# A change to a kernel

A Trainium2 kernel in Tile. Each change is traced through the code before it is run; then its result is given, and at the end why.

## The kernel

This version passes the check below.

~~~python
from contextlib import ExitStack
import concourse.bass as bass
import concourse.tile as tile
from concourse import mybir
from concourse.masks import make_identity
from concourse._compat import with_exitstack
F32 = mybir.dt.float32
I32 = mybir.dt.int32
AF = mybir.ActivationFunctionType
ALU = mybir.AluOpType
AX = mybir.AxisListType
P = 128
GROUPS = 32
EPS = 1e-5
HEADS0, D0 = 4, 64
HEADS1, D1 = 8, 32
TB = 512
DEN_MAX = 1e25
RDEN_MAX = 1e20
class Later:
    def __init__(self):
        self.queue = []
    def after(self, steps, fn):
        self.queue.append([steps, fn])
    def tick(self):
        due = []
        for q in self.queue:
            q[0] -= 1
        due = [q for q in self.queue if q[0] <= 0]
        self.queue = [q for q in self.queue if q[0] > 0]
        for _, fn in due:
            fn()
    def flush(self):
        while self.queue:
            self.tick()
@with_exitstack
def kernel_body(
    ctx: ExitStack,
    tc: tile.TileContext,
    x: bass.AP,
    w_proj: bass.AP,
    b_proj: bass.AP,
    w_out: bass.AP,
    b_out: bass.AP,
    gn1_w: bass.AP,
    gn1_b: bass.AP,
    gn2_w: bass.AP,
    gn2_b: bass.AP,
    qkv_wT: bass.AP,
    proj_wT: bass.AP,
    proj_b: bass.AP,
    phys_bias: bass.AP,
    mlp_w1T: bass.AP,
    mlp_b1: bass.AP,
    mlp_w2T: bass.AP,
    mlp_b2: bass.AP,
    out: bass.AP,
):
    nc = tc.nc
    B, C, S = x.shape
    HID = mlp_w1T.shape[1]
    CC = C // P
    SB = S // P
    NT = S // TB
    HC = HID // P
    GSZ = C // GROUPS
    const = ctx.enter_context(tc.tile_pool(name="const", bufs=1))
    wp = const.tile([P, CC, 3, HEADS0, D0], F32, name="wp")
    for t in (1, 0, 2):
        for cc in range(CC):
            nc.scalar.dma_start(
                wp[:, cc, t],
                w_proj[cc * P : (cc + 1) * P, :].rearrange(
                    "p (h t d) -> p t h d", t=3, d=D0
                )[:, t],
            )
    bp = b_proj.rearrange("(g i t d) -> i t d g", i=2, t=3, d=D0)
    bqk = const.tile([P, 2, HEADS0 // 2], F32, name="bqk")
    for i in range(2):
        for t in range(2):
            nc.gpsimd.dma_start(bqk[i * D0 : (i + 1) * D0, t, :], bp[i, t])
    bv = const.tile([P, HEADS0, D0], F32, name="bv")
    nc.gpsimd.dma_start(
        bv,
        b_proj.rearrange("(h t d) -> t h d", t=3, d=D0)[2].partition_broadcast(P),
    )
    pb = const.tile([P, HEADS1], F32, name="pb")
    nc.gpsimd.dma_start(pb, phys_bias.partition_broadcast(P))
    def load_vec(v, n, name):
        t = const.tile([P, n], F32, name=name)
        nc.gpsimd.dma_start(t, v.rearrange("(c p) -> p c", p=P))
        return t
    bo = load_vec(b_out, CC, "bo")
    g1w = load_vec(gn1_w, CC, "g1w")
    g1b = load_vec(gn1_b, CC, "g1b")
    g2w = load_vec(gn2_w, CC, "g2w")
    g2b = load_vec(gn2_b, CC, "g2b")
    pjb = load_vec(proj_b, CC, "pjb")
    m1b = load_vec(mlp_b1, HC, "m1b")
    m2b = load_vec(mlp_b2, CC, "m2b")
    def load_mat(w, name):
        k, n = w.shape
        t = const.tile([P, k // P, n], F32, name=name)
        nc.scalar.dma_start(t, w.rearrange("(c p) n -> p c n", p=P))
        return t
    wo = load_mat(w_out, "wo")
    wq = load_mat(qkv_wT, "wq")
    wpj = load_mat(proj_wT, "wpj")
    w1 = load_mat(mlp_w1T, "w1")
    w2 = load_mat(mlp_w2T, "w2")
    ident = const.tile([P, P], F32, name="ident")
    make_identity(nc, ident)
    gind = const.tile([P, P // GSZ], F32, name="gind")
    nc.vector.tensor_reduce(
        gind, ident.rearrange("p (g j) -> p g j", j=GSZ), AX.X, ALU.add
    )
    gavg = const.tile([P, P // GSZ, GSZ], F32, name="gavg")
    nc.vector.tensor_scalar(
        gavg,
        gind.unsqueeze(2).to_broadcast([P, P // GSZ, GSZ]),
        1.0 / GSZ,
        None,
        ALU.mult,
    )
    gavg = gavg.rearrange("p g j -> p (g j)")
    mhalf = const.tile([P, CC], F32, name="mhalf")
    nc.gpsimd.memset(mhalf, -0.5)
    ones = const.tile([P, D0], F32, name="ones")
    nc.gpsimd.memset(ones, 1.0)
    ebias = const.tile([P, HEADS1], F32, name="ebias")
    nc.scalar.activation(ebias, pb, AF.Exp)
    eones = const.tile([P, HEADS1, D1], F32, name="eones")
    nc.vector.tensor_copy(eones, ebias.unsqueeze(2).to_broadcast([P, HEADS1, D1]))
    in_range = const.tile([P, 1], I32, name="in_range")
    with ExitStack() as first:
        first_pass(
            first, tc, x, out,
            dict(
                wp=wp, bqk=bqk, bv=bv, pb=pb, bo=bo, g1w=g1w, g1b=g1b, g2w=g2w,
                g2b=g2b, pjb=pjb, m1b=m1b, m2b=m2b, wo=wo, wq=wq, wpj=wpj, w1=w1,
                w2=w2, ident=ident, gavg=gavg, mhalf=mhalf, ones=ones, eones=eones,
                in_range=in_range,
            ),
        )
    good = nc.values_load(in_range[0:1, 0:1], min_val=0, max_val=1)
    with tc.If(good == 0):
        with ExitStack() as again:
            general_pass(
                again, tc, x, out,
                dict(
                    wp=wp, bqk=bqk, bv=bv, pb=pb, bo=bo, g1w=g1w, g1b=g1b, g2w=g2w,
                    g2b=g2b, pjb=pjb, m1b=m1b, m2b=m2b, wo=wo, wq=wq, wpj=wpj, w1=w1,
                    w2=w2, ident=ident, gavg=gavg, mhalf=mhalf,
                ),
            )
def first_pass(ctx, tc, x, out, k):
    nc = tc.nc
    B, C, S = x.shape
    CC, SB, NT = C // P, S // P, S // TB
    HC = k["w1"].shape[2] // P
    later = Later()
    act = ctx.enter_context(tc.tile_pool(name="act", bufs=1))
    work = ctx.enter_context(tc.tile_pool(name="work", bufs=2))
    small = ctx.enter_context(tc.tile_pool(name="small", bufs=4))
    ps_s = ctx.enter_context(
        tc.tile_pool(name="ps_s", bufs=3, space=bass.MemoryType.PSUM)
    )
    ps_a = ctx.enter_context(
        tc.tile_pool(name="ps_a", bufs=2, space=bass.MemoryType.PSUM)
    )
    def wide(name):
        return ps_s.tile([P, 2, TB], F32, tag="s", name=name)
    def bank(name):
        return ps_a.tile([P, TB], F32, tag="acc", name=name)
    blocks = 2 * B * NT * CC
    dsum = act.tile([P, blocks], F32, name="dsum")
    rsum = act.tile([P, blocks], F32, name="rsum")
    block = iter(range(blocks))
    def load_x(b):
        t = act.tile([P, CC, S], F32, tag="x", name=f"x_{b}", bufs=3)
        for cc in range(CC):
            nc.sync.dma_start(t[:, cc, :], x[b, cc * P : (cc + 1) * P, :])
        return t
    def attention(layer, b, D, qT, kT, v_of, ones_of, scale, project):
        key = f"{layer}_{b}"
        G = P // D
        pairs = G // 2
        kbs = 2 // pairs
        items = [(t, c) for t in range(NT) for c in range(CC)]
        steps = SB // kbs
        res = act.tile([P, CC, S], F32, tag="res", name=f"res_{key}")
        accs, held, sums = {}, {}, {}
        pending = None
        def scores(i, j):
            t, c = items[i]
            es = []
            for kb in range(j * kbs, (j + 1) * kbs):
                s = [wide(f"s_{key}_{i}_{kb}_{n}") for n in range(pairs)]
                for g in range(G):
                    nc.tensor.matmul(
                        s[g // 2][:, g % 2, :],
                        kT[g * D : (g + 1) * D, c, kb * P : (kb + 1) * P],
                        qT[g * D : (g + 1) * D, c, t * TB : (t + 1) * TB],
                        start=True,
                        stop=True,
                    )
                for n in range(pairs):
                    e = work.tile(
                        [P, 2, TB], F32, tag="e", name=f"e_{key}_{i}_{kb}_{n}", bufs=7
                    )
                    nc.scalar.activation(e, s[n], AF.Exp, scale=scale)
                    es.append((kb, n, e))
            return i, j, es
        def weigh(i, j, es):
            t, c = items[i]
            if j == 0:
                accs[i] = bank(f"acc_{key}_{i}")
            for kb, n, e in es:
                for m in range(2):
                    g = 2 * n + m
                    nc.tensor.matmul(
                        accs[i][g * D : (g + 1) * D, :],
                        v_of(c * G + g, kb),
                        e[:, m, :],
                        start=(kb == 0),
                        stop=(kb == SB - 1),
                    )
            for kb, n, e in es:
                if kb == 0:
                    held[i, n] = e
                    continue
                if kb == 1:
                    sums[i, n] = work.tile(
                        [P, 2, TB], F32, tag="es", name=f"es_{key}_{i}_{n}", bufs=4
                    )
                nc.vector.tensor_add(
                    sums[i, n], held.pop((i, n)) if kb == 1 else sums[i, n], e
                )
            if j == steps - 1:
                r = res[:, c, t * TB : (t + 1) * TB]
                nc.scalar.copy(r, accs.pop(i))
                later.after(1, lambda: normalise(i, r))
        def normalise(i, r):
            t, c = items[i]
            den = bank(f"den_{key}_{i}")
            for g in range(G):
                nc.tensor.matmul(
                    den[g * D : (g + 1) * D, :],
                    ones_of(c * G + g),
                    sums[i, g // 2][:, g % 2, :],
                    start=True,
                    stop=True,
                )
            rden = work.tile([P, TB], F32, tag="rden", name=f"rden_{key}_{i}", bufs=2)
            at = next(block)
            nc.vector.reciprocal(rden, den)
            for src, dst in ((den, dsum), (rden, rsum)):
                copy = work.tile([P, TB], F32, tag="copy", name=f"copy_{key}_{i}", bufs=1)
                nc.scalar.activation(
                    copy, src, AF.Identity, accum_out=dst[:, at : at + 1]
                )
            nc.vector.tensor_mul(r, r, rden)
            if c == CC - 1:
                later.after(2, lambda: project(t, res))
        for i in range(len(items)):
            for j in range(steps):
                now = scores(i, j)
                if pending:
                    weigh(*pending)
                pending = now
                yield
        weigh(*pending)
        yield
    def out_proj(key, w, nk, src, bias, xs, t, stats):
        ps = wide(f"{key}_{t}")
        for co in range(CC):
            for kc in range(nk):
                nc.tensor.matmul(
                    ps[:, co, :],
                    w[:, kc, co * P : (co + 1) * P],
                    src(kc),
                    start=(kc == 0),
                    stop=(kc == nk - 1),
                )
        for co in range(CC):
            y = xs[:, co, t * TB : (t + 1) * TB]
            nc.vector.scalar_tensor_tensor(
                y, ps[:, co, :], bias[:, co : co + 1], y, ALU.add, ALU.add
            )
            if stats is not None:
                nc.vector.bn_stats(stats[:, co, t, :], y)
    def group_norm(key, src, stats, gw, gb, y):
        st = {}
        def means():
            mv = small.tile([P, CC, 2], F32, tag="mv", name=f"mv_{key}")
            for cc in range(CC):
                nc.vector.bn_aggr(mv[:, cc, :], stats[:, cc].rearrange("p t k -> p (t k)"))
            mean_c = small.tile([P, CC], F32, tag="mean_c", name=f"mean_c_{key}")
            nc.vector.tensor_copy(mean_c, mv[:, :, 0])
            st.update(mv=mv, mean_c=mean_c)
            later.after(1, variances)
        def variances():
            ps = bank(f"gm_{key}")
            nc.tensor.matmul(ps[:, :CC], k["gavg"], st["mean_c"], start=True, stop=True)
            mean = small.tile([P, CC], F32, tag="mean", name=f"mean_{key}")
            nc.vector.tensor_copy(mean, ps[:, :CC])
            dv = small.tile([P, CC], F32, tag="dv", name=f"dv_{key}")
            nc.vector.tensor_sub(dv, st["mean_c"], mean)
            sq = small.tile([P, CC], F32, tag="sq", name=f"sq_{key}")
            nc.vector.tensor_mul(sq, dv, dv)
            tv = small.tile([P, CC], F32, tag="tv", name=f"tv_{key}")
            nc.vector.tensor_add(tv, sq, st["mv"][:, :, 1])
            st.update(mean=mean, tv=tv)
            later.after(1, apply)
        def apply():
            ps = bank(f"gv_{key}")
            nc.tensor.matmul(ps[:, :CC], k["gavg"], st["tv"], start=True, stop=True)
            ve = small.tile([P, CC], F32, tag="ve", name=f"ve_{key}")
            nc.vector.tensor_scalar(ve, ps[:, :CC], EPS, None, ALU.add)
            rstd = small.tile([P, CC], F32, tag="rstd", name=f"rstd_{key}")
            nc.gpsimd.tensor_tensor(rstd, ve, k["mhalf"], ALU.pow)
            a = small.tile([P, CC], F32, tag="ga", name=f"ga_{key}")
            nc.vector.tensor_mul(a, rstd, gw)
            ma = small.tile([P, CC], F32, tag="gma", name=f"gma_{key}")
            nc.vector.tensor_mul(ma, st["mean"], a)
            c = small.tile([P, CC], F32, tag="gc", name=f"gc_{key}")
            nc.vector.tensor_sub(c, gb, ma)
            for t in range(NT):
                sl = slice(t * TB, (t + 1) * TB)
                for cc in range(CC):
                    nc.vector.tensor_scalar(
                        y[:, cc, sl], src[:, cc, sl],
                        a[:, cc : cc + 1], c[:, cc : cc + 1], ALU.mult, ALU.add,
                    )
        means()
    def qkv(key, D, src, weights, b_qk, b_v, v_op, qT, kT, v_dst):
        def qk(ch, which, dst):
            ps = wide(f"qk_{key}_{ch}_{which}")
            for t in range(NT):
                for cc in range(CC):
                    nc.tensor.matmul(
                        ps[:, t, :],
                        weights(cc, which)[:, ch * P : (ch + 1) * P],
                        src[:, cc, t * TB : (t + 1) * TB],
                        start=(cc == 0),
                        stop=(cc == CC - 1),
                    )
            d = dst[:, ch, :].rearrange("p (t s) -> p t s", t=NT)
            if b_qk is None:
                nc.scalar.copy(d, ps)
            else:
                nc.scalar.activation(
                    d, ps, AF.Identity, bias=b_qk[:, which, ch : ch + 1]
                )
        def v(half):
            ps = wide(f"v_{key}_{half}")
            n = SB // 2
            for i in range(n):
                sb = half * n + i
                o = ps[:, i // 2, (i % 2) * C : (i % 2 + 1) * C]
                for cc in range(CC):
                    nc.tensor.matmul(
                        o,
                        src[:, cc, sb * P : (sb + 1) * P],
                        weights(cc, 2),
                        start=(cc == 0),
                        stop=(cc == CC - 1),
                    )
            H = C // D
            nc.vector.tensor_tensor(
                v_dst[:, half * n : (half + 1) * n],
                ps.rearrange("p a (b h d) -> p (a b) h d", b=2, d=D),
                b_v.unsqueeze(1).to_broadcast([P, n, H, D]),
                v_op,
            )
        qk(0, 1, kT)
        yield
        qk(0, 0, qT)
        yield
        v(0)
        yield
        v(1)
        yield
        for ch in range(1, CC):
            qk(ch, 1, kT)
            yield
            qk(ch, 0, qT)
            yield
    def qkv_0(b, xb):
        q = act.tile([P, CC, S], F32, tag="q0", name=f"q0_{b}")
        kk = act.tile([P, CC, S], F32, tag="k0", name=f"k0_{b}")
        v = act.tile([P, SB, HEADS0, D0], F32, tag="v0", name=f"v0_{b}")
        return (q, kk, v), qkv(
            f"a{b}", D0, xb,
            lambda cc, which: k["wp"][:, cc, which].rearrange("p h d -> p (h d)"),
            k["bqk"], k["bv"], ALU.add, q, kk, v,
        )
    def qkv_1(b, xn):
        q = act.tile([P, CC, S], F32, tag="q1", name=f"q1_{b}")
        kk = act.tile([P, CC, S], F32, tag="k1", name=f"k1_{b}")
        v = act.tile([P, SB, HEADS1, D1], F32, tag="v1", name=f"v1_{b}")
        return (q, kk, v), qkv(
            f"b{b}", D1, xn,
            lambda cc, which: k["wq"][:, cc, which * C : (which + 1) * C],
            None, k["eones"], ALU.mult, q, kk, v,
        )
    def attention_0(b, qkv_tiles, xb, norm):
        q, kk, v = qkv_tiles
        stats = small.tile([P, CC, NT, 6], F32, tag="st0", name=f"st0_{b}", bufs=2)
        def project(t, res):
            out_proj(
                f"o{b}", k["wo"], CC,
                lambda kc: res[:, kc, t * TB : (t + 1) * TB],
                k["bo"], xb, t, stats,
            )
            if t == NT - 1:
                norm(stats)
        return attention(
            "a", b, D0, q, kk, lambda h, kb: v[:, kb, h], lambda h: k["ones"],
            float(D0) ** -0.5, project,
        )
    def attention_1(b, qkv_tiles, xb, norm):
        q, kk, v = qkv_tiles
        stats = small.tile([P, CC, NT, 6], F32, tag="st1", name=f"st1_{b}", bufs=2)
        def project(t, res):
            out_proj(
                f"j{b}", k["wpj"], CC,
                lambda kc: res[:, kc, t * TB : (t + 1) * TB],
                k["pjb"], xb, t, stats,
            )
            if t == NT - 1:
                norm(stats)
        return attention(
            "b", b, D1, q, kk, lambda h, kb: v[:, kb, h], lambda h: k["eones"][:, h],
            float(D1) ** -0.5, project,
        )
    def mlp(b, xb, hn):
        gs = {}
        def hidden(t):
            for hp in range(HC // 2):
                ps = wide(f"m1_{b}_{t}_{hp}")
                for n in range(2):
                    hc = 2 * hp + n
                    for cc in range(CC):
                        nc.tensor.matmul(
                            ps[:, n, :],
                            k["w1"][:, cc, hc * P : (hc + 1) * P],
                            hn[:, cc, t * TB : (t + 1) * TB],
                            start=(cc == 0),
                            stop=(cc == CC - 1),
                        )
                    g = work.tile([P, TB], F32, tag="g", name=f"g_{b}_{t}_{hc}", bufs=9)
                    nc.scalar.activation(
                        g, ps[:, n, :], AF.Gelu, bias=k["m1b"][:, hc : hc + 1]
                    )
                    gs[t, hc] = g
        def reduce(t, co, half):
            n = TB // 2
            ps = wide(f"m2_{b}_{t}_{co}_{half}")[:, 0, :n]
            for hc in range(HC):
                nc.tensor.matmul(
                    ps,
                    k["w2"][:, hc, co * P : (co + 1) * P],
                    gs[t, hc][:, half * n : (half + 1) * n],
                    start=(hc == 0),
                    stop=(hc == HC - 1),
                )
            y = xb[:, co, t * TB + half * n : t * TB + (half + 1) * n]
            nc.vector.scalar_tensor_tensor(
                y, ps, k["m2b"][:, co : co + 1], y, ALU.add, ALU.add
            )
            if half:
                nc.sync.dma_start(
                    out[b, co * P : (co + 1) * P, t * TB : (t + 1) * TB],
                    xb[:, co, t * TB : (t + 1) * TB],
                )
        pieces = []
        for t in range(NT):
            pieces.append(lambda t=t: hidden(t))
            for co in range(CC):
                for half in range(2):
                    pieces.append(lambda t=t, co=co, half=half: reduce(t, co, half))
        return pieces
    def run(stage, fill=None):
        for n, _ in enumerate(stage):
            later.tick()
            for piece in (fill or {}).get(n, ()):
                piece()
    def normed(name):
        return act.tile([P, CC, S], F32, tag="gn", name=name, bufs=2)
    FILL = (1, 2, 6, 9, 12, 15, 16, 20, 23, 27)
    xs = {0: load_x(0)}
    tiles0, stage = qkv_0(0, xs[0])
    run(stage)
    pieces = []
    for b in range(B):
        if b + 1 < B:
            xs[b + 1] = load_x(b + 1)
        xn = normed(f"xn_{b}")
        run(
            attention_0(
                b, tiles0, xs[b],
                lambda st, b=b, xn=xn: group_norm(
                    f"g{b}", xs[b], st, k["g1w"], k["g1b"], xn
                ),
            )
        )
        if b + 1 < B:
            tiles0, stage = qkv_0(b + 1, xs[b + 1])
            run(stage)
        else:
            for piece in pieces[:5]:
                piece()
                later.tick()
            pieces = pieces[5:]
        later.flush()
        tiles1, stage = qkv_1(b, xn)
        run(stage)
        hn = normed(f"hn_{b}")
        run(
            attention_1(
                b, tiles1, xs[b],
                lambda st, b=b, hn=hn: group_norm(
                    f"h{b}", xs[b], st, k["g2w"], k["g2b"], hn
                ),
            ),
            {at: [piece] for at, piece in zip(FILL, pieces)},
        )
        pieces = mlp(b, xs[b], hn)
    later.flush()
    for piece in pieces:
        piece()
    ok = small.tile([P, 2], F32, name="ok", bufs=1)
    for j, (what, most) in enumerate(((dsum, DEN_MAX), (rsum, RDEN_MAX))):
        top = small.tile([P, 1], F32, tag="top", name=f"top_{j}")
        nc.vector.tensor_reduce(top, what, AX.X, ALU.add)
        nc.vector.tensor_scalar(ok[:, j : j + 1], top, most, None, ALU.is_le)
    both = small.tile([P, 1], F32, name="both", bufs=1)
    nc.vector.tensor_mul(both, ok[:, 0:1], ok[:, 1:2])
    row = bank("ok_row")
    nc.tensor.transpose(row[0:1, :P], both, k["ident"])
    least = small.tile([P, 1], F32, name="least", bufs=1)
    nc.vector.tensor_reduce(least[0:1], row[0:1, :P], AX.X, ALU.min)
    nc.vector.tensor_copy(k["in_range"][0:1], least[0:1])
def general_pass(ctx, tc, x, out, k):
    nc = tc.nc
    B, C, S = x.shape
    CC, SB, NT, QT = C // P, S // P, S // TB, TB // P
    HC = k["w1"].shape[2] // P
    act = ctx.enter_context(tc.tile_pool(name="g_act", bufs=1))
    work = ctx.enter_context(tc.tile_pool(name="g_work", bufs=2))
    small = ctx.enter_context(tc.tile_pool(name="g_small", bufs=2))
    ps_s = ctx.enter_context(
        tc.tile_pool(name="g_ps_s", bufs=2, space=bass.MemoryType.PSUM)
    )
    ps_m = ctx.enter_context(
        tc.tile_pool(name="g_ps_m", bufs=4, space=bass.MemoryType.PSUM)
    )
    pbs = small.tile([P, HEADS1], F32, name="pbs", bufs=1)
    nc.vector.tensor_scalar(pbs, k["pb"], float(D1) ** 0.5, None, ALU.mult)
    def mm_tile(name):
        return ps_m.tile([P, TB], F32, tag="mm", name=name)
    def attention(key, H, D, qA, kA, vA, scale, bias, resT):
        nb = H // qA.shape[1]
        per = P // D
        for t in range(NT):
            tb = slice(t * TB, (t + 1) * TB)
            for h in range(H):
                lo, sl = (h % nb) * 64, h // nb
                nm = small.tile([P, QT], F32, tag="nm", name=f"nm_{key}_{t}_{h}")
                for j in range(QT):
                    qb = t * QT + j
                    s = ps_s.tile([P, NT, TB], F32, tag="s", name=f"m_{key}_{t}_{h}_{j}")
                    for u in range(NT):
                        nc.tensor.matmul(
                            s[:, u, :],
                            qA[lo : lo + D, sl, qb * P : (qb + 1) * P],
                            kA[lo : lo + D, sl, u * TB : (u + 1) * TB],
                            start=True,
                            stop=True,
                        )
                    nc.vector.tensor_reduce(
                        nm[:, j : j + 1], s, AX.XY, ALU.max, negate=True
                    )
                row = mm_tile(f"row_{key}_{t}_{h}")
                for j in range(QT):
                    nc.tensor.transpose(
                        row[0:1, j * P : (j + 1) * P], nm[:, j : j + 1], k["ident"]
                    )
                d = qA[lo + D : lo + D + 1, sl, tb]
                if bias is None:
                    nc.vector.tensor_copy(d, row[0:1, :])
                else:
                    nc.vector.tensor_scalar(
                        d, row[0:1, :], pbs[0:1, h : h + 1], None, ALU.subtract
                    )
                acc = mm_tile(f"acc_{key}_{t}_{h}")
                for kb in range(SB):
                    s = ps_s.tile([P, NT, TB], F32, tag="s", name=f"w_{key}_{t}_{h}_{kb}")
                    nc.tensor.matmul(
                        s[:, 0, :],
                        kA[lo : lo + D + 1, sl, kb * P : (kb + 1) * P],
                        qA[lo : lo + D + 1, sl, tb],
                        start=True,
                        stop=True,
                    )
                    e = work.tile([P, TB], F32, tag="e", name=f"e_{key}_{t}_{h}_{kb}")
                    nc.scalar.activation(
                        e, s[:, 0, :], AF.Exp, scale=scale,
                        bias=0.0 if bias is None else bias[:, h : h + 1],
                    )
                    nc.tensor.matmul(
                        acc[: 2 * D, :],
                        vA[:, kb, h].rearrange("p o d -> p (o d)"),
                        e,
                        start=(kb == 0),
                        stop=(kb == SB - 1),
                    )
                rden = work.tile([P, TB], F32, tag="rden", name=f"rden_{key}_{t}_{h}")
                nc.vector.reciprocal(rden[:D, :], acc[D : 2 * D, :])
                r0 = (h % per) * D
                nc.vector.tensor_mul(
                    resT[r0 : r0 + D, h // per, tb], acc[:D, :], rden[:D, :]
                )
    def out_proj(key, w, nk, src, bias, xs, t, stats):
        for co in range(CC):
            ps = mm_tile(f"{key}_{t}_{co}")
            for kc in range(nk):
                nc.tensor.matmul(
                    ps,
                    w[:, kc, co * P : (co + 1) * P],
                    src(kc),
                    start=(kc == 0),
                    stop=(kc == nk - 1),
                )
            y = xs[:, co, t * TB : (t + 1) * TB]
            nc.vector.scalar_tensor_tensor(
                y, ps, bias[:, co : co + 1], y, ALU.add, ALU.add
            )
            if stats is not None:
                nc.vector.bn_stats(stats[:, co, t, :], y)
    def group_norm(key, src, stats, gw, gb):
        def tiny(name):
            return small.tile([P, CC], F32, tag=name, name=f"{name}_{key}")
        mv = small.tile([P, CC, 2], F32, tag="mv", name=f"mv_{key}")
        for cc in range(CC):
            nc.vector.bn_aggr(mv[:, cc, :], stats[:, cc].rearrange("p t k -> p (t k)"))
        mean_c, mean, dv, sq, tv = (tiny(n) for n in ("mean_c", "mean", "dv", "sq", "tv"))
        ve, rstd, a, ma, c = (tiny(n) for n in ("ve", "rstd", "a", "ma", "c"))
        nc.vector.tensor_copy(mean_c, mv[:, :, 0])
        ps = mm_tile(f"gm_{key}")
        nc.tensor.matmul(ps[:, :CC], k["gavg"], mean_c, start=True, stop=True)
        nc.vector.tensor_copy(mean, ps[:, :CC])
        nc.vector.tensor_sub(dv, mean_c, mean)
        nc.vector.tensor_mul(sq, dv, dv)
        nc.vector.tensor_add(tv, sq, mv[:, :, 1])
        ps2 = mm_tile(f"gv_{key}")
        nc.tensor.matmul(ps2[:, :CC], k["gavg"], tv, start=True, stop=True)
        nc.vector.tensor_scalar(ve, ps2[:, :CC], EPS, None, ALU.add)
        nc.gpsimd.tensor_tensor(rstd, ve, k["mhalf"], ALU.pow)
        nc.vector.tensor_mul(a, rstd, gw)
        nc.vector.tensor_mul(ma, mean, a)
        nc.vector.tensor_sub(c, gb, ma)
        y = act.tile([P, CC, S], F32, tag="gn", name=f"gn_{key}")
        for cc in range(CC):
            nc.vector.tensor_scalar(
                y[:, cc, :], src[:, cc, :],
                a[:, cc : cc + 1], c[:, cc : cc + 1], ALU.mult, ALU.add,
            )
        return y
    def qkv(key, H, D, src, weights, b_qk, b_v):
        nb, per = (1, 2) if D == 64 else (2, 4)
        qA = act.tile([P, H // nb, S], F32, tag="qA", name=f"qA_{key}")
        kA = act.tile([P, H // nb, S], F32, tag="kA", name=f"kA_{key}")
        vA = act.tile([P, SB, H, 2, D], F32, tag="vA", name=f"vA_{key}")
        for i in range(nb):
            nc.gpsimd.memset(kA[i * 64 + D : i * 64 + D + 1], 1.0)
        nc.gpsimd.memset(vA[:, :, :, 1, :], 1.0)
        for ch in range(CC):
            for which, dst in ((0, qA), (1, kA)):
                for t in range(NT):
                    ps = mm_tile(f"qk_{key}_{ch}_{which}_{t}")
                    for cc in range(CC):
                        nc.tensor.matmul(
                            ps,
                            weights(cc, which)[:, ch * P : (ch + 1) * P],
                            src[:, cc, t * TB : (t + 1) * TB],
                            start=(cc == 0),
                            stop=(cc == CC - 1),
                        )
                    for i in range(per):
                        h = ch * per + i
                        lo = (h % nb) * 64
                        d = dst[lo : lo + D, h // nb, t * TB : (t + 1) * TB]
                        p = ps[i * D : (i + 1) * D, :]
                        if b_qk is None:
                            nc.vector.tensor_copy(d, p)
                        else:
                            bias = b_qk[i * D : (i + 1) * D, which, ch : ch + 1]
                            nc.vector.tensor_scalar(d, p, bias, None, ALU.add)
        for sb in range(SB):
            ps = mm_tile(f"v_{key}_{sb}")
            for cc in range(CC):
                nc.tensor.matmul(
                    ps[:, :C],
                    src[:, cc, sb * P : (sb + 1) * P],
                    weights(cc, 2),
                    start=(cc == 0),
                    stop=(cc == CC - 1),
                )
            psv = ps[:, :C].rearrange("p (h d) -> p h d", d=D)
            if b_v is None:
                nc.vector.tensor_copy(vA[:, sb, :, 0, :], psv)
            else:
                nc.vector.tensor_tensor(vA[:, sb, :, 0, :], psv, b_v, ALU.add)
        return qA, kA, vA
    with tc.For_i(0, B, 1) as b:
        xb = act.tile([P, CC, S], F32, tag="x", name="gx")
        nc.sync.dma_start(
            xb, x[bass.ds(b, 1)].rearrange("o (c p) s -> p (o c) s", p=P)
        )
        res = act.tile([P, CC, S], F32, tag="res", name="gres")
        st = small.tile([P, CC, NT, 6], F32, tag="st", name="gst0")
        attention(
            "ga", HEADS0, D0,
            *qkv(
                "ga", HEADS0, D0, xb,
                lambda cc, which: k["wp"][:, cc, which].rearrange("p h d -> p (h d)"),
                k["bqk"], k["bv"],
            ),
            float(D0) ** -0.5, None, res,
        )
        for t in range(NT):
            out_proj(
                "go", k["wo"], CC, lambda kc: res[:, kc, t * TB : (t + 1) * TB],
                k["bo"], xb, t, st,
            )
        xn = group_norm("gg", xb, st, k["g1w"], k["g1b"])
        res1 = act.tile([P, CC, S], F32, tag="res", name="gres1")
        st1 = small.tile([P, CC, NT, 6], F32, tag="st", name="gst1")
        attention(
            "gb", HEADS1, D1,
            *qkv(
                "gb", HEADS1, D1, xn,
                lambda cc, which: k["wq"][:, cc, which * C : (which + 1) * C],
                None, None,
            ),
            float(D1) ** -0.5, k["pb"], res1,
        )
        for t in range(NT):
            out_proj(
                "gj", k["wpj"], CC, lambda kc: res1[:, kc, t * TB : (t + 1) * TB],
                k["pjb"], xb, t, st1,
            )
        hn = group_norm("gh", xb, st1, k["g2w"], k["g2b"])
        for t in range(NT):
            g = act.tile([P, HC, TB], F32, tag="g", name=f"gg_{t}")
            for hc in range(HC):
                ps = mm_tile(f"gm1_{t}_{hc}")
                for cc in range(CC):
                    nc.tensor.matmul(
                        ps,
                        k["w1"][:, cc, hc * P : (hc + 1) * P],
                        hn[:, cc, t * TB : (t + 1) * TB],
                        start=(cc == 0),
                        stop=(cc == CC - 1),
                    )
                nc.scalar.activation(
                    g[:, hc, :], ps, AF.Gelu, bias=k["m1b"][:, hc : hc + 1]
                )
            out_proj("gm2", k["w2"], HC, lambda kc: g[:, kc, :], k["m2b"], xb, t, None)
        nc.sync.dma_start(
            out[bass.ds(b, 1)].rearrange("o (c p) s -> p (o c) s", p=P), xb
        )
def kernel(**inputs):
    import numpy as _np
    import concourse.bacc as _bacc
    import concourse.tile as _tile
    from concourse import mybir as _mybir
    from concourse.bass_utils import run_bass_kernel_spmd as _run
    x = _np.asarray(inputs["x"])
    B, C, H, W = x.shape
    given = {"x": x.reshape(B, C, H * W)}
    for name in (
        "L0_conv_w_proj", "L0_conv_b_proj", "L0_conv_w_out", "L0_conv_b_out",
        "L1_conv_gn1_w", "L1_conv_gn1_b", "L1_conv_gn2_w", "L1_conv_gn2_b",
        "L1_conv_qkv_w", "L1_conv_proj_w", "L1_conv_proj_b", "L1_conv_phys_bias",
        "L1_conv_mlp_w1", "L1_conv_mlp_b1", "L1_conv_mlp_w2", "L1_conv_mlp_b2",
    ):
        a = _np.asarray(inputs[name])
        if name in ("L1_conv_qkv_w", "L1_conv_proj_w", "L1_conv_mlp_w1", "L1_conv_mlp_w2"):
            a = a.T
        elif name == "L1_conv_phys_bias":
            a = a.reshape(-1)
        given[name] = a
    nc = _bacc.Bacc("TRN2", target_bir_lowering=False, num_devices=1)
    arrays, args = {}, []
    for name, a in given.items():
        a = _np.ascontiguousarray(a)
        arrays[f"in_{name}_dram"] = a
        args.append(nc.dram_tensor(f"in_{name}_dram", a.shape, _mybir.dt.from_np(a.dtype), kind="ExternalInput").ap())
    args.append(nc.dram_tensor("out_0_dram", (B, C, H * W), F32, kind="ExternalOutput").ap())
    with _tile.TileContext(nc) as tc:
        kernel_body(tc, *args)
    r = _run(nc, [arrays], core_ids=[0])
    return r.results[0]["out_0_dram"].reshape(B, C, H, W)
~~~

## The check

Each version is built for the chip and then run in the instruction-level simulator with its race detector on. The run must end, and the outputs must be finite and agree with the reference within bounds. A version can fail by a data race, a semaphore race, a deadlock, NaN or inf, wrong values, a read of memory that it has not written, or a refusal by the build. The simulator fills memory that was never written with NaN and refuses most reads of bytes that still belong to an earlier tile. Tile gives a tile its slot at its first write; tiles of one tag take their slots in the order in which the code first writes them, while other ready work may be reordered; a deadlock over slots is found when the kernel is built.

## Change 1, to the kernel above

~~~diff
--- before.py
+++ after.py
@@ -184,62 +184,58 @@
     def attention(layer, b, D, qT, kT, v_of, ones_of, scale, project):
         key = f"{layer}_{b}"
         G = P // D
-        pairs = G // 2
-        kbs = 2 // pairs
         items = [(t, c) for t in range(NT) for c in range(CC)]
-        steps = SB // kbs
+        units = [(i, kb) for i in range(len(items)) for kb in range(SB)]
+        per = 6 // G
+        steps = [units[n : n + per] for n in range(0, len(units), per)]
         res = act.tile([P, CC, S], F32, tag="res", name=f"res_{key}")
         accs, held, sums = {}, {}, {}
-        pending = None
-        def scores(i, j):
+        def scores(i, kb):
             t, c = items[i]
+            tiles = [wide(f"s_{key}_{i}_{kb}_{n}") for n in range(G // 2)]
+            for g in range(G):
+                nc.tensor.matmul(
+                    tiles[g // 2][:, g % 2, :],
+                    kT[g * D : (g + 1) * D, c, kb * P : (kb + 1) * P],
+                    qT[g * D : (g + 1) * D, c, t * TB : (t + 1) * TB],
+                    start=True,
+                    stop=True,
+                )
             es = []
-            for kb in range(j * kbs, (j + 1) * kbs):
-                s = [wide(f"s_{key}_{i}_{kb}_{n}") for n in range(pairs)]
-                for g in range(G):
-                    nc.tensor.matmul(
-                        s[g // 2][:, g % 2, :],
-                        kT[g * D : (g + 1) * D, c, kb * P : (kb + 1) * P],
-                        qT[g * D : (g + 1) * D, c, t * TB : (t + 1) * TB],
-                        start=True,
-                        stop=True,
-                    )
-                for n in range(pairs):
-                    e = work.tile(
-                        [P, 2, TB], F32, tag="e", name=f"e_{key}_{i}_{kb}_{n}", bufs=7
-                    )
-                    nc.scalar.activation(e, s[n], AF.Exp, scale=scale)
-                    es.append((kb, n, e))
-            return i, j, es
-        def weigh(i, j, es):
+            for n, s in enumerate(tiles):
+                e = work.tile(
+                    [P, 2, TB], F32, tag="e", name=f"e_{key}_{i}_{kb}_{n}", bufs=8
+                )
+                nc.scalar.activation(e, s, AF.Exp, scale=scale)
+                es.append(e)
+            return i, kb, es
+        def weigh(i, kb, es):
             t, c = items[i]
-            if j == 0:
+            if kb == 0:
                 accs[i] = bank(f"acc_{key}_{i}")
-            for kb, n, e in es:
-                for m in range(2):
-                    g = 2 * n + m
-                    nc.tensor.matmul(
-                        accs[i][g * D : (g + 1) * D, :],
-                        v_of(c * G + g, kb),
-                        e[:, m, :],
-                        start=(kb == 0),
-                        stop=(kb == SB - 1),
-                    )
-            for kb, n, e in es:
-                if kb == 0:
-                    held[i, n] = e
-                    continue
-                if kb == 1:
-                    sums[i, n] = work.tile(
-                        [P, 2, TB], F32, tag="es", name=f"es_{key}_{i}_{n}", bufs=4
-                    )
-                nc.vector.tensor_add(
-                    sums[i, n], held.pop((i, n)) if kb == 1 else sums[i, n], e
-                )
-            if j == steps - 1:
+            for g in range(G):
+                nc.tensor.matmul(
+                    accs[i][g * D : (g + 1) * D, :],
+                    v_of(c * G + g, kb),
+                    es[g // 2][:, g % 2, :],
+                    start=(kb == 0),
+                    stop=(kb == SB - 1),
+                )
+            if kb == 0:
+                held[i] = es
+                return
+            if kb == 1:
+                sums[i] = [
+                    work.tile([P, 2, TB], F32, tag="es", name=f"es_{key}_{i}_{n}", bufs=4)
+                    for n in range(G // 2)
+                ]
+            for n, e in enumerate(es):
+                d = sums[i][n]
+                nc.vector.tensor_add(d, held[i][n] if kb == 1 else d, e)
+            if kb == SB - 1:
                 r = res[:, c, t * TB : (t + 1) * TB]
                 nc.scalar.copy(r, accs.pop(i))
-                later.after(1, lambda: normalise(i, r))
+                later.after(2, lambda: normalise(i, r))
         def normalise(i, r):
             t, c = items[i]
             den = bank(f"den_{key}_{i}")
@@ -247,29 +243,32 @@
                 nc.tensor.matmul(
                     den[g * D : (g + 1) * D, :],
                     ones_of(c * G + g),
-                    sums[i, g // 2][:, g % 2, :],
+                    sums[i][g // 2][:, g % 2, :],
                     start=True,
                     stop=True,
                 )
             rden = work.tile([P, TB], F32, tag="rden", name=f"rden_{key}_{i}", bufs=2)
+            nc.vector.reciprocal(rden, den)
+            nc.vector.tensor_mul(r, r, rden)
+            later.after(2, lambda: guard(i, den, rden))
+            if c == CC - 1:
+                later.after(2, lambda: project(t, res))
+        def guard(i, den, rden):
             at = next(block)
-            nc.vector.reciprocal(rden, den)
             for src, dst in ((den, dsum), (rden, rsum)):
                 copy = work.tile([P, TB], F32, tag="copy", name=f"copy_{key}_{i}", bufs=1)
                 nc.scalar.activation(
                     copy, src, AF.Identity, accum_out=dst[:, at : at + 1]
                 )
-            nc.vector.tensor_mul(r, r, rden)
-            if c == CC - 1:
-                later.after(2, lambda: project(t, res))
-        for i in range(len(items)):
-            for j in range(steps):
-                now = scores(i, j)
-                if pending:
-                    weigh(*pending)
-                pending = now
-                yield
-        weigh(*pending)
+        pending = []
+        for step in steps:
+            now = [scores(*u) for u in step]
+            for p in pending:
+                weigh(*p)
+            pending = now
+            yield
+        for p in pending:
+            weigh(*p)
         yield
     def out_proj(key, w, nk, src, bias, xs, t, stats):
         ps = wide(f"{key}_{t}")
@@ -373,19 +372,13 @@
                 b_v.unsqueeze(1).to_broadcast([P, n, H, D]),
                 v_op,
             )
-        qk(0, 1, kT)
-        yield
-        qk(0, 0, qT)
-        yield
-        v(0)
-        yield
-        v(1)
-        yield
+        pieces = [
+            lambda: qk(0, 1, kT), lambda: qk(0, 0, qT), lambda: v(0), lambda: v(1)
+        ]
         for ch in range(1, CC):
-            qk(ch, 1, kT)
-            yield
-            qk(ch, 0, qT)
-            yield
+            pieces.append(lambda ch=ch: qk(ch, 1, kT))
+            pieces.append(lambda ch=ch: qk(ch, 0, qT))
+        return pieces
     def qkv_0(b, xb):
         q = act.tile([P, CC, S], F32, tag="q0", name=f"q0_{b}")
         kk = act.tile([P, CC, S], F32, tag="k0", name=f"k0_{b}")
@@ -436,24 +429,23 @@
         )
     def mlp(b, xb, hn):
         gs = {}
-        def hidden(t):
-            for hp in range(HC // 2):
-                ps = wide(f"m1_{b}_{t}_{hp}")
-                for n in range(2):
-                    hc = 2 * hp + n
-                    for cc in range(CC):
-                        nc.tensor.matmul(
-                            ps[:, n, :],
-                            k["w1"][:, cc, hc * P : (hc + 1) * P],
-                            hn[:, cc, t * TB : (t + 1) * TB],
-                            start=(cc == 0),
-                            stop=(cc == CC - 1),
-                        )
-                    g = work.tile([P, TB], F32, tag="g", name=f"g_{b}_{t}_{hc}", bufs=9)
-                    nc.scalar.activation(
-                        g, ps[:, n, :], AF.Gelu, bias=k["m1b"][:, hc : hc + 1]
-                    )
-                    gs[t, hc] = g
+        def hidden(t, hp):
+            ps = wide(f"m1_{b}_{t}_{hp}")
+            for n in range(2):
+                hc = 2 * hp + n
+                for cc in range(CC):
+                    nc.tensor.matmul(
+                        ps[:, n, :],
+                        k["w1"][:, cc, hc * P : (hc + 1) * P],
+                        hn[:, cc, t * TB : (t + 1) * TB],
+                        start=(cc == 0),
+                        stop=(cc == CC - 1),
+                    )
+                g = work.tile([P, TB], F32, tag="g", name=f"g_{b}_{t}_{hc}", bufs=9)
+                nc.scalar.activation(
+                    g, ps[:, n, :], AF.Gelu, bias=k["m1b"][:, hc : hc + 1]
+                )
+                gs[t, hc] = g
         def reduce(t, co, half):
             n = TB // 2
             ps = wide(f"m2_{b}_{t}_{co}_{half}")[:, 0, :n]
@@ -476,7 +468,8 @@
                 )
         pieces = []
         for t in range(NT):
-            pieces.append(lambda t=t: hidden(t))
+            for hp in range(HC // 2):
+                pieces.append(lambda t=t, hp=hp: hidden(t, hp))
             for co in range(CC):
                 for half in range(2):
                     pieces.append(lambda t=t, co=co, half=half: reduce(t, co, half))
@@ -484,15 +477,18 @@
     def run(stage, fill=None):
         for n, _ in enumerate(stage):
             later.tick()
-            for piece in (fill or {}).get(n, ()):
-                piece()
+            if fill and n in fill:
+                fill[n]()
+    def run_pieces(pieces):
+        for piece in pieces:
+            piece()
+            later.tick()
     def normed(name):
         return act.tile([P, CC, S], F32, tag="gn", name=name, bufs=2)
-    FILL = (1, 2, 6, 9, 12, 15, 16, 20, 23, 27)
     xs = {0: load_x(0)}
-    tiles0, stage = qkv_0(0, xs[0])
-    run(stage)
-    pieces = []
+    tiles0, first_qkv = qkv_0(0, xs[0])
+    run_pieces(first_qkv)
+    ml = []
     for b in range(B):
         if b + 1 < B:
             xs[b + 1] = load_x(b + 1)
@@ -505,17 +501,15 @@
                 ),
             )
         )
+        first_qkv = []
         if b + 1 < B:
-            tiles0, stage = qkv_0(b + 1, xs[b + 1])
-            run(stage)
-        else:
-            for piece in pieces[:5]:
-                piece()
-                later.tick()
-            pieces = pieces[5:]
+            tiles0, first_qkv = qkv_0(b + 1, xs[b + 1])
+        gap = first_qkv if b == 0 else ml[:8]
+        run_pieces(gap)
         later.flush()
-        tiles1, stage = qkv_1(b, xn)
-        run(stage)
+        fill = ml[12:] + (first_qkv if b > 0 else [])
+        tiles1, second_qkv = qkv_1(b, xn)
+        run_pieces(second_qkv[:4] + ml[8:12] + second_qkv[4:])
         hn = normed(f"hn_{b}")
         run(
             attention_1(
@@ -524,12 +518,11 @@
                     f"h{b}", xs[b], st, k["g2w"], k["g2b"], hn
                 ),
             ),
-            {at: [piece] for at, piece in zip(FILL, pieces)},
-        )
-        pieces = mlp(b, xs[b], hn)
+            {3 * n + 1: piece for n, piece in enumerate(fill)},
+        )
+        ml = mlp(b, xs[b], hn)
     later.flush()
-    for piece in pieces:
-        piece()
+    run_pieces(ml)
     ok = small.tile([P, 2], F32, name="ok", bufs=1)
     for j, (what, most) in enumerate(((dsum, DEN_MAX), (rsum, RDEN_MAX))):
         top = small.tile([P, 1], F32, tag="top", name=f"top_{j}")
~~~

### Trace

1. The hunks in order.
- `attention` head: `units` of (item, kb), `per = 6 // G`; touches the step count.
- `scores`: one kb per call; tag "e" goes from `bufs=7` to `bufs=8` (pool `work`, SBUF); tag "s" (`ps_s`, 3 slots).
- `weigh`: one kb per call; `held[i]`, `sums[i]` become lists; `normalise` delay 1 becomes 2; tags "acc" (`ps_a`, 2 slots), "es".
- `normalise`/`guard`: the accumulating copies of `den` and `rden` move 2 ticks later; `tensor_mul` now precedes them.
- Step loop: `pending` is a list.
- `qkv`: generator becomes a list of 6 pieces.
- `mlp`: `hidden` split per `hp`; tags "s", "g".
- `run`, `run_pieces`, batch loop: new placement of qkv and mlp pieces; tags q0/k0/v0, "gn", "x".

2. Shapes. `HEADS0 * D0 = 256` gives C = 256, CC = 2. `wide` is [P, 2, TB] and `qk` writes `ps[:, t, :]` for t < NT, with `v` viewing n = SB//2 = 4, so NT = 2, S = 1024, SB = 8, 4 items, 32 units. HID is not printed. `ml[:8]`, `ml[8:12]`, `ml[12:]` fit 16 pieces, that is HC = 8 (4 hidden + 4 reduce per t), in line with `bufs=9` on "g". B is not printed.

3. Step sizes. Layer a: G = 2, per = 3, 11 steps. Layer b: G = 4, `6 // 4 = 1`, 32 steps, 33 yields. Iteration k scores step k, weighs step k-1, then `later.tick()` runs tick k.

4. SBUF space: does the extra "e" slot (2·512·4 = 4096 B per partition) fit? Bytes per partition, HC = 8.
- const: wp 6144, wo 2048, wq 6144, wpj 2048, w1 8192, w2 8192 = 32768; bv 1024, eones 1024, ident 512, gavg 512, ones 256, gind 64; 13 small tiles, at most 64 B each, up to about 800. Near 37,000.
- act: x 3·8192, res 8192, six q/k/v 49152, gn 16384 = 98304, plus dsum and rsum at 32·B bytes each.
- work: e 32768, es 16384, rden 4096, copy 2048, g 18432 = 73728.
- small: 11 tags × 4 slots × 32 = 1408, st0/st1 4 × 96, top and three singles about 220: near 2,000.
Total about 211,300 to 211,600. The Trainium skill, "SBUF — State Buffer", gives about 208 KiB usable per partition. About 1,200 B remains, so it fits narrowly. PSUM is unchanged: 3·2 + 2 = 8 banks.

5. Tag "e", layer a. Iteration k writes 3 tiles while the 3 of step k-1 are unread, plus a held kb 0 tile. Unit 8 (item 1, kb 0) is weighed in iteration 3 and read again by `held[i][n]` in iteration 4, whose scores write units 12 to 14. Live tiles: 8 to 14, seven of 8 slots. Layer b: 2 held, 2 pending, 2 new. No shortage.

6. Tag "s". Three `wide` tiles per step in layer a, each freed by its own Exp, which needs only an "e" slot. Tags "es": item i+1 allocates two in layer b after `normalise` of item i is traced; 4 slots hold both items' tiles.

7. Tag "acc", layer a, by first write. acc_0: iteration 1. Unit 7 lies in step 2, so iteration 3 copies acc_0 out and writes acc_1 (unit 8). `later.after(2, ...)` queued in iteration 3 fires at tick 4: den_0 is written, holding the second slot beside acc_1. `guard(0)` is queued inside tick 4 and is traced at tick 6.

8. Unit 15 and unit 16 share step 5 and are weighed in iteration 6: acc_1 is copied, acc_2 written. acc_2 needs a slot while den_0's last reader is traced later. acc_1 is freed by `nc.scalar.copy(r, accs.pop(i))`, which precedes it; and `guard(0)` needs only `den`, `rden` and the "copy" slot, none downstream of acc_2. Either slot frees without a cycle.

9. Continuing: den_1 at tick 7 beside acc_2; `guard(1)` at tick 9. Unit 23 is in step 7 (iteration 8 copies acc_2); unit 24 in step 8, so acc_3 is written in iteration 9 beside den_1. den_2 is due at tick 9. The queue holds guard(1) (queued at tick 7), project, then normalise(2) (queued in iteration 8), so `guard(1)` is traced before den_2's matmul. acc_3 closes in iteration 11, den_3 follows two ticks later. At no point do three tiles need slots with the freeing read behind the writer.

10. Layer b. Item i closes in iteration 8i+8, acc_{i+1} opens at 8i+9, den_i at tick 8i+9, guard at 8i+11. Two live at most. Norm banks: after iteration 11 of layer a (tick T), normalise(3) at T+1, guard(3) then project at T+3, `gm` T+4, `gv` T+5; den_3 is free by then. Tag "rden" (2 slots): rden_i is released by guard(i) before rden_{i+2}.

11. `dsum`/`rsum`: each normalise queues one guard; `later.flush()` before the last `run_pieces(ml)` drains them, so all `blocks` columns are written before `tensor_reduce(top, ...)`. `guard` only reads `den`, after VectorE's reciprocal; Tile orders same-bank accesses by two engines. `rden` is not modified by `tensor_mul(r, r, rden)`.

12. Deferred work at the end of `attention_1(b)`: final weigh at yield 32, tick T. project at T+3, `apply` at T+5 writing hn_b. These fall on ticks 2 and 4 of `attention_0(b+1)`. The next first write of tag "res" (1 slot) is in iteration 3, after project(b) was traced at tick 2. project needs an "s" slot; score tiles drain until acc_0's copy, which needs res, which needs project's reads. Score tiles already holding slots are freed by Exp; e tiles traced before project (units 0 to 8, nine tiles, 8 slots) are freed by acc_0's matmuls and adds for units 0 and 1, which need an acc slot (den_3 frees by guard) and an "es" slot (freed by normalise). No cycle.

13. mlp placement. `ml[:8]` (t = 0) reads hn_{b-1}, written in step 12's tick 4. `ml[8:12]` are hidden(1, ·); "g" tiles of t = 0 are read by reduces traced earlier. `ml[12:]` runs at fill keys 1, 4, 7, 10; qkv pieces at 13 to 28, all below 33. For b = 0 `ml` is empty and `gap` is qkv_0(1).

14. Tags across batches. "gn": xn_b is written in the flush, after xn_{b-1} is done; hn_{b-1} is last read in `ml[8:12]`, before hn_b's write. "x": x_{b+1} needs x_{b-2}, whose last stores were traced in `attention_1(b-1)`. q0/k0/v0 of b+1 are written after `attention_0(b)` read the old ones and before `attention_0(b+1)`. `xn` is written by `later.flush()` ahead of `second_qkv`.

15. Operands. The PSUM partition slices, `start=(kb == 0)` and quadrants per head are as before; heads occupy disjoint quadrants, which the Trainium skill, "PSUM — Partial Sum Buffer", calls independent for accumulation groups. den's `start` lands in another bank than the open acc.

16. Weighing. No certain fault was found. The risks are the SBUF margin of step 4 and a slot deadlock on "acc". The riskiest new access is `guard`'s late read of `den`, closed by the queue order of step 9, where `later.after(2, lambda: guard(i, den, rden))` comes due ahead of the next `bank(f"den_...")`. The forecast is a pass.

Verdict before the run: it passes the check (chance of passing: 70 in 100).

### Result

The version passed the check.

## Why change 1 passed

A near version failed with a data race:

~~~text
PsumBankConflict: PSUM bank conflict (core 0): PE WRITE(s_b_0_0_1_0_0_651) and the earlier PE WRITE(s_b_0_0_1_0_0_651) both use PSUM bank 2, partitions 0-31, and nothing orders them: the earlier instruction is PE instruction #247 and engine PE is only synchronized with PE instructions through #242. PSUM collision: two Tensor Engine matmuls from different row tiles (stationary operands at SBUF partitions 0 and 32, tiling mode 32x128) write the same PSUM bank quadrant (partitions 0-127 and 0-127) without ordering. The PE array runs different row tiles of one tiling mode concurrently; on trn2 this is NRT error 1004 (PSUM_COLLISION) at 4 or more fp32 columns per matmul and silently wrong sums at [cut]
~~~

From that version to this one (the hunks that bear on the fault; 2 others are left out):

~~~diff
--- before.py
+++ after.py
@@ -185,85 +185,53 @@
         key = f"{layer}_{b}"
         G = P // D
-        H2 = TB // 2
         items = [(t, c) for t in range(NT) for c in range(CC)]
-        steps = []
-        if G == 2:
-            blocks_ = [(i, kb, None) for i in range(len(items)) for kb in range(SB)]
-            steps = [blocks_[n : n + 3] for n in range(0, len(blocks_), 3)]
-        else:
-            for i in range(0, len(items), 2):
-                two = [(i + n, kb) for n in range(2) for kb in range(SB)]
-                for n in range(0, len(two), 3):
-                    if n + 3 > len(two):
-                        steps.append([(*u, None) for u in two[n:]])
-                        continue
-                    steps.append([(*two[n], None), (*two[n + 1], 0)])
-                    steps.append([(*two[n + 1], 1), (*two[n + 2], None)])
+        units = [(i, kb) for i in range(len(items)) for kb in range(SB)]
+        per = 6 // G
+        steps = [units[n : n + per] for n in range(0, len(units), per)]
         res = act.tile([P, CC, S], F32, tag="res", name=f"res_{key}")
         accs, held, sums = {}, {}, {}
-        def scores(i, kb, part):
+        def scores(i, kb):
             t, c = items[i]
-            name = f"{key}_{i}_{kb}_{part}"
-            nq = TB if part is None else H2
-            q0 = t * TB + (part or 0) * H2
-            per = 2 * TB // nq
-            out = []
-            tiles = [
-                wide(f"s_{name}_{n}").rearrange("p a b -> p (a b)").rearrange(
-                    "p (g q) -> p g q", q=nq
-                )
-                for n in range(G // per)
-            ]
+            tiles = [wide(f"s_{key}_{i}_{kb}_{n}") for n in range(G // 2)]
             for g in range(G):
                 nc.tensor.matmul(
-                    tiles[g // per][:, g % per, :],
+                    tiles[g // 2][:, g % 2, :],
                     kT[g * D : (g + 1) * D, c, kb * P : (kb + 1) * P],
-                    qT[g * D : (g + 1) * D, c, q0 : q0 + nq],
+                    qT[g * D : (g + 1) * D, c, t * TB : (t + 1) * TB],
                     start=True,
                     stop=True,
                 )
+            es = []
             for n, s in enumerate(tiles):
-                e = work.tile([P, 2, TB], F32, tag="e", name=f"e_{name}_{n}", bufs=8)
-                e = e.rearrange("p a b -> p (a b)").rearrange("p (g q) -> p g q", q=nq)
+                e = work.tile(
+                    [P, 2, TB], F32, tag="e", name=f"e_{key}_{i}_{kb}_{n}", bufs=8
+                )
                 nc.scalar.activation(e, s, AF.Exp, scale=scale)
-                out.append((n * per, e))
-            return (i, kb, part), out
-        def weigh(at, es):
-            i, kb, part = at
+                es.append(e)
+            return i, kb, es
+        def weigh(i, kb, es):
             t, c = items[i]
-            sl = slice(0, TB) if part is None else slice(part * H2, (part + 1) * H2)
             if kb == 0:
                 accs[i] = bank(f"acc_{key}_{i}")
-            for g0, e in es:
-                for m in range(e.shape[1]):
-                    g = g0 + m
-                    nc.tensor.matmul(
-                        accs[i][g * D : (g + 1) * D, sl],
-                        v_of(c * G + g, kb),
-                        e[:, m, :],
-                        start=(kb == 0),
-                        stop=(kb == SB - 1),
-                    )
+            for g in range(G):
+                nc.tensor.matmul(
+                    accs[i][g * D : (g + 1) * D, :],
+                    v_of(c * G + g, kb),
+                    es[g // 2][:, g % 2, :],
+                    start=(kb == 0),
+                    stop=(kb == SB - 1),
+                )
             if kb == 0:
                 held[i] = es
-            else:
-                if i not in sums:
-                    sums[i] = work.tile(
-                        [P, 4, TB], F32, tag="es", name=f"es_{key}_{i}", bufs=2
-                    )
-                for g0, e in es:
-                    n = e.shape[1]
-                    if kb > 1:
-                        d = sums[i][:, g0 : g0 + n, sl]
-                        nc.vector.tensor_add(d, d, e)
-                    else:
-                        for h0, h in held[i]:
-                            if g0 <= h0 < g0 + n:
-                                nc.vector.tensor_add(
-                                    sums[i][:, h0 : h0 + 2, sl],
-                                    h[:, :, sl],
-                                    e[:, h0 - g0 : h0 - g0 + 2, :],
-                                )
-            if kb == SB - 1 and part != 0:
+                return
+            if kb == 1:
+                sums[i] = [
+                    work.tile([P, 2, TB], F32, tag="es", name=f"es_{key}_{i}_{n}", bufs=4)
+                    for n in range(G // 2)
+                ]
+            for n, e in enumerate(es):
+                d = sums[i][n]
+                nc.vector.tensor_add(d, held[i][n] if kb == 1 else d, e)
+            if kb == SB - 1:
                 r = res[:, c, t * TB : (t + 1) * TB]
                 nc.scalar.copy(r, accs.pop(i))
~~~

The weak place is the score matmul in `scores`. In layer b, D = 32, so the four heads read `kT[g * D : (g + 1) * D, ...]` from partitions 0, 32, 64 and 96: four row tiles, each writing all 128 output partitions. The deciding rule stands in the message and in the Trainium skill, "PSUM — Partial Sum Buffer": different row tiles must not write one bank at the same time.

The line that keeps it right is `tiles[g // 2][:, g % 2, :]`. A `wide` tile is [P, 2, TB], and 512 fp32 is one 2 KiB bank, so each head has its own bank. The kernel before the change had the same layout in `s[g // 2][:, g % 2, :]`.

The near version cut blocks into halves: `nq = H2` = 256 and `per = 2 * TB // nq` = 4, so `tiles[g // per][:, g % per, :]` put heads 0 and 1 at columns 0-255 and 256-511 of one bank. The message names `s_b_0_0_1_0_0_651` (layer b, item 0, kb 1, part 0) and stationary partitions 0 and 32, which are those two heads. A chip run of this version: not run.

The trace in hindsight. The forecast was right. Steps 4 to 14 (space, slots, first writes) decided it, but the real risk went unexamined: step 15 passed the slices as "as before" and never counted banks per row tile in `scores`.

Step 9 is false for B > 1: "At no point do three tiles need slots with the freeing read behind the writer." At tick 4 of `attention_0(b+1)`, den_0 and then `gv` are written while acc_1 is open, three tiles for 2 slots; the freeing reads come in iteration 6 and tick 6. It holds because neither read depends on `gv`.

Step 14 is false for B > 1 where it says that `xn` is written by `later.flush()`: `apply` comes due at T+5, the fifth tick of `run_pieces(gap)`, which has 6 or 8 pieces. The write still precedes `second_qkv`, so no harm follows.

Steps 2, 4 and 13 rested on a guessed HC = 8. The result settles the SBUF margin and the "acc" slot doubt.

To carry over. When a change regroups or resizes matmuls whose operands start at different partitions (row tiles), count the output columns per head and confirm that each row tile writes its own 2 KiB PSUM bank.
